# A change to a kernel

A Trainium2 kernel in raw Bass. Each change is traced through the code before it is run; then its result is given, and at the end why.

## The inputs

From the reference program:

~~~python
kernel_name = 'mk_conv_preact_d2_conv_nchw512_r4_e65bf3'
~~~

The reference program's inputs, by name, type and shape:

~~~text
x: float32 [32, 128, 56, 56]
L0_conv_w_offset: float32 [3, 1, 3]
L0_conv_w_deform: float32 [1, 1, 3]
L0_conv_b_deform: float32 [1]
L1_conv_k1_w: float32 [64, 128]
L1_conv_k1_b: float32 [64]
L1_conv_k1_g: float32 [64]
L1_conv_k1_be: float32 [64]
L1_conv_k1_m: float32 [64]
L1_conv_k1_v: float32 [64]
L1_conv_k2_w: float32 [64, 64]
L1_conv_k2_b: float32 [64]
L1_conv_k2_g: float32 [64]
L1_conv_k2_be: float32 [64]
L1_conv_k2_m: float32 [64]
L1_conv_k2_v: float32 [64]
L1_conv_q1_w: float32 [64, 128]
L1_conv_q1_b: float32 [64]
L1_conv_q1_g: float32 [64]
L1_conv_q1_be: float32 [64]
L1_conv_q1_m: float32 [64]
L1_conv_q1_v: float32 [64]
L1_conv_q2_w: float32 [64, 64]
L1_conv_q2_b: float32 [64]
L1_conv_q2_g: float32 [64]
L1_conv_q2_be: float32 [64]
L1_conv_q2_m: float32 [64]
L1_conv_q2_v: float32 [64]
L1_conv_v_w: float32 [64, 128]
L1_conv_v_b: float32 [64]
L1_conv_w_w: float32 [128, 64]
L1_conv_w_b: float32 [128]
~~~

## The kernel

This version passes the check below. Parts that the changes do not touch are left out, as marked.

~~~python
from contextlib import ExitStack
import concourse.bass as bass
from concourse import mybir
F32 = mybir.dt.float32
F32R = mybir.dt.float32r
I32 = mybir.dt.int32
ALU = mybir.AluOpType
ACT = mybir.ActivationFunctionType
P = 128
NIMG = 32
ROUND = 4
ROUNDS = (NIMG - 4) // ROUND
H = W = 56
HALO = 4
HD = 64
GN = 4
EPS = 1e-5
NEG = -1e30
LN3 = 1.0986122886681098
TAPS = 3
UNITS = 7
STRIPS = 7
SIDE = 8
UPIX = SIDE * SIDE
SPIX = UNITS * UPIX
CHUNKS = 8
BLOCKS = 8
PROWS = H + 2 * HALO
BPIX = PROWS * SIDE
PAIRS = 4
KEYS = 4 * UPIX
TILES = 25
BATCH = 448
RAWPIX = PROWS * W
RAWS = 4
RING = 5
EPAIRS = (TILES + 1) // 2
ESTRIPS = 4
BTYPES = 5
SCALE, TRANSPOSE, CONTEXT, FINAL = 1, 3, 5, 6
G_SLOT = [-10, -6, -3, 1, 4, 8, 11]
V_SLOT = [-8, -7, -4, -1, 4, 7, 10, 13]
STATS = {-5: (0,), -3: (1,), 0: (2,), 2: (3,), 3: (4,), 6: (5,), 8: (6,)}
LOAD = 15
CH = dict(aggr=10, c1=11, d1=12, c2=14, d3=15, p3=15, c3=19, d4=20, a4=21, p4=21, d6=24,
          a6=24, d7=25, p7=25, c4=27, d9=28, p9=28, c5=30, d11=31, p11=31, pw=33, c6=34, d13=35,
          pb=36)
CHAIN_READS = ((2, "d1"), (4, "d3"), (7, "d4"), (11, "d9"), (13, "d11"), (16, "d13"))
N_DG, N_PG, N_CG, N_AG = 16, 33 + 4 + 9, 6, 4
def half_tile(h):
    return divmod(h, UNITS)
def last_tile(s):
    return (UNITS * s + UNITS - 1) // 2
def special(t):
    return t < TILES - 1 and half_tile(2 * t)[0] != half_tile(2 * t + 1)[0]
class Image:
    def __init__(self, offset, register=None):
        self.offset, self.register = offset, register
    def __add__(self, n):
        return Image(self.offset + n, self.register)
    def exists(self):
        return self.register is not None or 0 <= self.offset < NIMG
    def parity(self):
        return self.offset % 2
    def index(self):
        return self.offset if self.register is None else self.register * ROUND + self.offset
class Event:
    def __init__(self, sem, per, step=1):
        self.sem, self.per, self.step = sem, per, step
        self.before, self.here = 0, 0
    def next(self, n=1):
        self.here += n
        return self.sem
    def count(self, m, k):
        return max(0, m.offset // self.step * self.per + k - self.before)
    def end_part(self, rounds):
        self.before += self.here * rounds
        self.here = 0
def lagged(n, t, lag):
    return (n, t - lag) if t >= lag else (n + -1, t - lag + TILES)
def slots(first, last, drain=0, register=None):
    for o in range(first, last + 1):
        for t in range(TILES):
            yield Image(o, register), t
    for t in range(drain):
        yield Image(last + 1, register), t
def build(nc, x, par, w1, w2, wv, wo, bo, bv, wg, out):
    with ExitStack() as ctx:
        def sb(name, shape, dt=F32):
            return ctx.enter_context(nc.sbuf_tensor(name, shape, dt))
        def sem(name):
            return ctx.enter_context(nc.semaphore(name))
# ... lines 93 to 95 left out
        band = sb("band", [P, TAPS, P])
        conv = sb("conv", [P, TAPS, P])
# ... lines 98 to 100 left out
        base_f = sb("base_f", [P, TAPS])
# ... lines 102 to 108 left out
        cells = sb("cells", [P, 4, KEYS])
# ... lines 110 to 122 left out
        wg_s = sb("wg_s", [P, 13])
# ... lines 124 to 129 left out
        wobv = sb("wobv", [P, P])
# ... lines 131 to 134 left out
        b1x = sb("b1x", [P, 2])
        yb_row = sb("yb_row", [P, P])
        xb_diag = sb("xb_diag", [P, P])
        d_row = sb("d_row", [P, P])
        r_row = sb("r_row", [P, P])
# ... lines 140 to 155 left out
        hat_sum = sb("hat_sum", [P, P])
        diag = sb("diag", [P, P])
        pooled_row = sb("pooled_row", [P, P])
        junk = sb("junk", [P, P])
        ps_s = [ctx.enter_context(nc.psum_tensor(f"ps_s{i}", [P, 512], F32)) for i in range(2)]
        ps_t = [ctx.enter_context(nc.psum_tensor(f"ps_t{i}", [P, 512], F32)) for i in range(2)]
        ps_o = [ctx.enter_context(nc.psum_tensor(f"ps_o{i}", [P, 512], F32)) for i in range(2)]
        ps_p = ctx.enter_context(nc.psum_tensor("ps_p", [P, 512], F32))
        ps_v = ctx.enter_context(nc.psum_tensor("ps_v", [P, 512], F32))
        def strip_of(m, s):
            return raw[:, m.offset % RAWS, HALO * W:(HALO + H) * W].rearrange(
                "p (r c) -> p r c", c=W)[:, :, SIDE * s:SIDE * (s + 1)]
# ... lines 168 to 179 left out
        N_ID = 2
        N_IOTA = N_ID + 1 + 4
        N_BAND = N_IOTA + 3 + 4
        events = []
        def event(name, per, step=1):
            events.append(Event(sem(name), per, step))
            return events[-1]
# ... lines 187 to 208 left out
        dg, pg, cg, ag = event("dg", N_DG), event("pg", N_PG), event("cg", N_CG), event("ag", N_AG)
        K_COPIES = [1, 1, 3, 1, 3, 1, 3]
        def copies(g):
            return 16 * sum(K_COPIES[i] for i in range(g % 2, g + 1, 2))
        def items_at(n, t):
            for m, rel in ((n, t), (n + 1, t - TILES)):
                if m.exists():
                    yield m, rel
        def chain_at(n, t):
            for m, rel in ((n + 1, t + TILES), (n + 2, t), (n + 3, t - TILES)):
                if m.exists():
                    yield m, rel
        D, SQ, VE, R, T0, PL, POS, ZS, EX, GATE, RG, M1, AV, D1, SQ1, VE1, R1, BM, M1G = (
            0, 1, 2, 3, 4, 5, 6, 9, 10, 11, 12, 13, 14, 15, 16, 17, 18, 19, 20)
        X_A, X_B, Y_A, Y_B = 24, 28, 32, 36
        def col(c, n=1):
            return g1[:, c:c + n]
        def images(first, last, drain=0, register=None):
            with nc.Block() as block:
# ... lines 228 to 231 left out
                    def weights():
                        sp.wait_ge(v_zero, 1)
                        for s, d in ((w1_s[:], w1), (w2_s[0:HD, 0:HD], w2[0:HD, :]), (w2_s[HD:P, HD:P], w2[HD:P, :]),
                                     (wv_s[:], wv), (wo_s[:], wo), (bo_s[:], bo), (bv_s[:], bv)):
                            sp.dma_start(s, d).then_inc(in_w, 16)
                    def load(m):
                        sp.wait_ge(stored[m.parity()].sem, stored[m.parity()].count(m + -4, 16))
                        sp.wait_ge(x_in[m.parity()].sem, x_in[m.parity()].count(m + -2, 16))
                        sp.dma_start(raw[:, m.offset % RAWS, HALO * W:(HALO + H) * W],
                                     x[m.index(), :, :]).then_inc(x_in[m.parity()].next(16), 16)
                    def store(m):
                        sp.wait_ge(o_done.sem, o_done.count(m, STRIPS))
                        sp.dma_start(out[m.index(), :, :],
                                     raw[:, m.offset % RAWS, HALO * W:(HALO + H) * W]
                                     ).then_inc(stored[m.parity()].next(16), 16)
# ... lines 247 to 259 left out
                    def values(m, s):
                        sp.wait_ge(v_done.sem, v_done.count(m, s + 3))
                        sp.wait_ge(v_copied.sem, v_copied.count(m, 32 * (s // 2)))
                        sp.dma_start(v[0:HD, s, :, :], v[HD:P, s - 1, :, :]).then_inc(v_copied.next(16), 16)
                        sp.dma_start(v[HD:P, s, :, :], v[0:HD, s + 1, :, :]).then_inc(v_copied.next(16), 16)
                    def slot(n, t):
                        if t == LOAD and (n + 3).exists():
                            load(n + 3)
                            if n.offset == first:
                                weights()
                        m, k = lagged(n, t, FINAL)
                        if k == TILES - 1 and m.exists():
                            store(m)
                        for m, rel in items_at(n, t):
                            for g, at in enumerate(G_SLOT):
                                if rel == at + 2:
                                    keys(m, g)
                            for s in (1, 3, 5):
                                if rel == V_SLOT[s + 2] + 1:
                                    values(m, s)
# ... lines 280 to 284 left out
                def _(pe):
# ... lines 286 to 303 left out
                    def transposed(n, t):
                        j = t // 2
                        o = ps_t[(EPAIRS * n.parity() + j) % 2]
                        pe.wait_ge(n_done.sem, n_done.count(n, t + 1))
                        if t % 2 == 0:
                            pe.wait_ge(eT_done.sem, eT_done.count(n, j - 1))
                        base = KEYS * (t % 2)
                        for i in range(2):
                            last = nc.tensor.transpose(
                                o[:, base:base + KEYS].rearrange("p (a s k) -> p s a k", a=2, s=2)[:, i],
                                e[:, t % RING, P * i:P * (i + 1)], ident[:])
                        last.then_inc(t_done.next(), 1)
# ... lines 316 to 332 left out
                                    o[:, UPIX * max(0, c - 1):UPIX * min(UNITS, c + 1)], v[:, s, c, :],
                                    eT[:, UPIX * (base + a):UPIX * (base + b)], start=(c == 0),
                                    stop=(c == CHUNKS - 1), skip_group_check=True)
                        last.then_inc(c_done.next(), 1)
                    def hidden(m, g):
                        if g == 0:
                            pe.wait_ge(dg.sem, dg.count(m, 14))
                            pe.wait_ge(pg.sem, pg.count(m, 37))
                        pe.wait_ge(q_done.sem, q_done.count(m, g))
                        pe.wait_ge(k_done.sem, k_done.count(m, g))
                        nc.tensor.matmul(ps_p[:, 0:SPIX].rearrange("p (r c) -> p r c", c=SIDE), w1x[:, m.parity(), :],
                                         strip_of(m, g), start=True, stop=True).then_inc(h_ps.next(), 1)
                    def query_and_key(m, g):
                        pe.wait_ge(h_done.sem, h_done.count(m, g + 1))
                        nc.tensor.matmul(ps_p[:, 0:SPIX], w2T[:], hid[:], start=True,
                                         stop=True).then_inc(qk_ps.next(), 1)
                    def values(m, b):
                        i = b // 2
# ... lines 351 to 353 left out
                        if held and (m + 2).exists():
                            pe.wait_ge(dg.sem, dg.count(m + 2, max(held)))
                        if (m + 1).exists():
                            held = [k for k, at in CHAIN_READS if CH[at] <= V_SLOT[b] + TILES]
                            pe.wait_ge(dg.sem, dg.count(m + 1, max(held, default=0)))
                        held = [k for k, at in CHAIN_READS if CH[at] <= V_SLOT[b] + 2 * TILES]
                        pe.wait_ge(dg.sem, dg.count(m, max(held)))
                        for j in range(4):
                            last = nc.tensor.matmul(ps_v[:, P * j:P * (j + 1)], xb[:, i, 4 * (b % 2) + j, :, :].rearrange("p h k -> p (h k)"),
                                                    wvox[:, m.parity(), :], start=True, stop=True)
                        last.then_inc(v_ps.next(), 1)
                    def chain(m, at):
                        if at in (CH["c1"], CH["c2"], CH["c3"], CH["c4"], CH["c5"], CH["c6"]):
# ... lines 367 to 369 left out
                            else:
                                banks = sum(v_at <= at for v_at in V_SLOT)
                                pe.wait_ge(v_done.sem, v_done.count(m + -2, banks))
                        def avg(k, src, ready, to):
                            pe.wait_ge(dg.sem, dg.count(m, ready))
                            nc.tensor.matmul(ps_v[:, to:to + 1], group_avg[:], src, start=True,
                                             stop=True).then_inc(cg.next(), 1)
                        if at == CH["c1"]:
                            pe.wait_ge(g_const, N_BAND)
                            avg(1, st[:, 0:1], 1, 0)
                        if at == CH["c2"]:
                            avg(2, col(SQ), 3, 1)
                        if at == CH["c3"]:
                            pe.wait_ge(pg.sem, pg.count(m, 7))
                            for k in range(TAPS):
                                nc.tensor.matmul(ps_v[:, 4 + k:5 + k], conv[:, k, :], col(PL), start=True, stop=True)
                            nc.tensor.matmul(ps_v[:, 8:8 + P], ones[:], diag[:], start=True, stop=True).then_inc(cg.next(), 1)
                        if at == CH["c4"]:
                            pe.wait_ge(pg.sem, pg.count(m, 20))
                            nc.tensor.matmul(ps_v[:, 2:3], group_avg[:], col(M1), start=True, stop=True).then_inc(cg.next(), 1)
                        if at == CH["c5"]:
                            avg(5, col(SQ1), 12, 3)
                        if at == CH["c6"]:
                            pe.wait_ge(pg.sem, pg.count(m, 35))
                            nc.tensor.matmul(ps_v[:, 0:1], w1T[:], col(Y_B + m.parity()), start=True, stop=True)
                            nc.tensor.matmul(ps_v[:, P:2 * P], yb_row[:], wvoT[:], start=True, stop=True)
                            nc.tensor.matmul(ps_v[:, 2 * P:3 * P], ones[:], xb_diag[:], start=True,
                                             stop=True).then_inc(cg.next(), 1)
                    def tables(t):
                        if t == CH["c2"] + 1:
                            pe.wait_ge(g_const, N_ID)
                            pe.wait_ge(v_w, 3)
                            nc.tensor.transpose(ps_p[:, 0:P], w1_s[:], ident[:])
                            nc.tensor.transpose(ps_p[:, P:2 * P], w2_s[:], ident[:])
                            nc.tensor.transpose(ps_p[:, 2 * P:3 * P], wo_s[:], ident[:]).then_inc(t_w, 1)
                        if t == CH["c3"] - 1:
                            pe.wait_ge(v_tab, 3)
                            pe.wait_ge(dg.sem, dg.count(Image(0), 4))
                            nc.tensor.matmul(ps_v[:, 0:P], wv_s[0:HD, :], woT[0:HD, :], start=True, stop=True)
                            nc.tensor.matmul(ps_v[:, P:2 * P], bv_row[0:HD, :], woT[0:HD, :], start=True,
                                             stop=True).then_inc(t_vo, 1)
                        if t == CH["c3"]:
                            pe.wait_ge(v_w, 12)
                            pe.wait_ge(v_tab, 5)
                    def slot(n, t):
                        if n.offset == first + 1:
                            tables(t)
                        if n.exists():
                            scores(n, t)
                        m, k = lagged(n, t, TRANSPOSE)
                        if m.exists():
                            transposed(m, k)
                        for m, rel in items_at(n, t):
                            for g, at in enumerate(G_SLOT):
                                if rel == at:
                                    hidden(m, g)
                            if rel in V_SLOT:
                                values(m, V_SLOT.index(rel))
                        m, k = lagged(n, t, CONTEXT)
                        if m.exists():
                            context(m, k)
                        for m, rel in items_at(n, t):
                            for g, at in enumerate(G_SLOT):
                                if rel == at + 1:
                                    query_and_key(m, g)
                        for m, at in chain_at(n, t):
                            chain(m, at)
# ... lines 437 to 439 left out
                def _(act):
# ... lines 441 to 447 left out
                    def exponentials(n, t):
                        i = t % RING
                        act.wait_ge(z_done.sem, z_done.count(n, t + 1))
                        act.wait_ge(rz_done.sem, rz_done.count(n, t + 1 - RING))
                        nc.scalar.activation(e[:, i, :], e[:, i, :], ACT.Exp, bias=zmin[:, i:i + 1], scale=-1.0,
                                             accum_out=zs[:, i:i + 1]).then_inc(e_done.next(), 1)
# ... lines 454 to 466 left out
                    def queries(m, g):
                        act.wait_ge(qk_ps.sem, qk_ps.count(m, g + 1))
                        act.wait_ge(s_done.sem, s_done.count(m + -1, last_tile(g) + 1))
                        src = ps_p[0:HD, 0:SPIX].rearrange("p (u k) -> p u k", k=UPIX)
                        first = UNITS * g // 2
                        for b in range(2):
                            units = range((b + g) % 2, UNITS, 2)
                            at = (UNITS * g + units[0]) // 2
                            last = nc.scalar.activation(
                                qq[HD * b:HD * (b + 1), at:at + len(units), UPIX * b:UPIX * (b + 1)],
                                src[:, units[0]:UNITS:2, :], ACT.Relu, bias=bn_t[0:HD, 1:2])
                        last.then_inc(q_done.next(), 1)
                    def keys(m, g):
                        act.wait_ge(qk_ps.sem, qk_ps.count(m, g + 1))
                        act.wait_ge(s_done.sem, s_done.count(m + -1, last_tile(min(g + 1, STRIPS - 1)) + 1))
                        a = kk[0:HD, g, HALO * SIDE + HALO:HALO * SIDE + HALO + 1]
                        to = bass.AP(a.tensor, a.offset, [list(a.ap[0]), [BPIX - HALO, 2], [SIDE, H], [1, HALO]])
                        src = ps_p[HD:P, 0:SPIX].rearrange("p (r h c) -> p h r c", h=2, c=HALO)
                        nc.scalar.activation(to, src, ACT.Relu, bias=bn_t[HD:P, 1:2]).then_inc(k_done.next(), 1)
                    def slot(n, t):
                        if n.exists():
                            exponentials(n, t)
                        m, k = lagged(n, t, TRANSPOSE)
                        if m.exists() and (k % 2 == 1 or k == TILES - 1):
                            copy(m, k // 2)
                        for m, rel in items_at(n, t):
                            for g, at in enumerate(G_SLOT):
                                if rel == at:
                                    act.wait_ge(h_ps.sem, h_ps.count(m, g + 1))
                                    act.wait_ge(qk_ps.sem, qk_ps.count(m, g))
                                    nc.scalar.activation(hid[:], ps_p[:, 0:SPIX], ACT.Relu,
                                                         bias=b1x[:, m.parity():m.parity() + 1]).then_inc(h_done.next(), 1)
                                if rel == at + 1:
                                    keys(m, g)
                                    queries(m, g)
                        for m, at in chain_at(n, t):
                            if at == CH["a4"]:
                                act.wait_ge(dg.sem, dg.count(m, 6))
                                act.wait_ge(pg.sem, pg.count((m + -1), 13))
                                for k in range(TAPS):
                                    nc.scalar.activation(hats[:, k, 0, :], iota_f[:], ACT.Abs, bias=col(POS + k),
                                                         scale=-1.0).then_inc(ag.next(), 1)
                            if at == CH["a6"]:
                                act.wait_ge(dg.sem, dg.count(m, 8))
                                nc.scalar.activation(col(EX), col(ZS), ACT.Exp, bias=nbd[:, 0:1],
                                                     scale=-1.0).then_inc(ag.next(), 1)
                    for n, t in slots(first, last, drain, register):
                        slot(n, t)
                @block.gpsimd
                def _(gp):
                    n = [0]
                    def done(instruction):
                        n[0] += 1
                        instruction.then_inc(g_const, 1)
                        gp.wait_ge(g_const, n[0])
# ... lines 522 to 542 left out
                    def bn(instruction):
                        k[0] += 1
                        instruction.then_inc(g_bn, 1)
                        gp.wait_ge(g_bn, k[0])
# ... lines 547 to 560 left out
                    def chain(m, at):
                        def steps(first, *instructions):
                            for i, make in enumerate(instructions):
                                gp.wait_ge(pg.sem, pg.count(m, first + i))
                                make().then_inc(pg.next(), 1)
                        def rsqrt(to, ve, t):
                            return (lambda: gp.tensor_tensor(to, ve, mhalf[:, 0:1], ALU.pow),
                                    lambda: gp.tensor_tensor(t, to, to, ALU.mult),
                                    lambda: gp.tensor_tensor(t, t, ve, ALU.mult),
                                    lambda: gp.tensor_scalar(t, t, -0.5, 1.5, ALU.mult, ALU.add),
                                    lambda: gp.tensor_tensor(to, to, t, ALU.mult))
                        if at == CH["p3"]:
                            gp.wait_ge(dg.sem, dg.count(m, 4))
                            steps(0, *rsqrt(col(R), col(VE), col(T0)),
                                  lambda: gp.tensor_tensor(col(PL), col(D), col(R), ALU.mult),
                                  lambda: gp.tensor_scalar(diag[:], ident[:], col(PL), None, ALU.mult))
                        if at == CH["p4"]:
                            gp.wait_ge(ag.sem, ag.count(m, 3))
                            def tap(k):
                                far, hat = hats[:, k, 0, :], hats[:, k, 1, :]
                                return (lambda: gp.tensor_scalar(hat, far, -1.0, 1.0, ALU.mult, ALU.add),
                                        lambda: gp.tensor_scalar(hat, hat, 0.0, wg_s[:, 9 + k:10 + k], ALU.max, ALU.mult))
                            steps(7, *tap(0), *tap(1), *tap(2),
                                  lambda: gp.tensor_tensor(hat_sum[:], hats[:, 0, 1, :], hats[:, 1, 1, :], ALU.add),
                                  lambda: gp.tensor_tensor(hat_sum[:], hat_sum[:], hats[:, 2, 1, :], ALU.add))
                        if at == CH["p7"]:
                            gp.wait_ge(dg.sem, dg.count(m, 10))
                            gp.wait_ge(o_done.sem, o_done.count(m + -4, STRIPS))
                            a = col(X_A + m.offset % RAWS)
                            steps(15,
                                  lambda: gp.tensor_tensor(col(RG), col(R), col(GATE), ALU.mult),
                                  lambda: gp.tensor_scalar(a, col(RG), 1.0, None, ALU.add),
                                  lambda: gp.tensor_tensor(col(T0), col(RG), col(D), ALU.mult),
                                  lambda: gp.tensor_tensor(col(AV), a, a, ALU.mult),
                                  lambda: gp.tensor_tensor(col(M1), col(T0), st[:, 0:1], ALU.add),
                                  lambda: gp.tensor_tensor(col(AV), col(AV), st[:, 1:2], ALU.mult),
                                  lambda: gp.tensor_tensor(col(M1G), st[:, 0:1], col(D), ALU.subtract),
                                  lambda: gp.tensor_tensor(col(M1G), col(M1G), col(RG), ALU.mult))
                        if at == CH["p9"]:
                            gp.wait_ge(dg.sem, dg.count(m, 11))
                            steps(23,
                                  lambda: gp.tensor_tensor(col(BM), col(D1), col(M1), ALU.subtract),
                                  lambda: gp.tensor_tensor(col(BM), col(BM), col(M1G), ALU.subtract),
                                  lambda: gp.tensor_tensor(col(X_B + m.parity()), bo_s[:], col(M1G), ALU.subtract))
                        if at == CH["p11"]:
                            gp.wait_ge(dg.sem, dg.count(m, 13))
                            steps(26, *rsqrt(col(R1), col(VE1), col(T0)),
                                  lambda: gp.tensor_tensor(col(Y_A + m.parity()), col(X_A + m.offset % RAWS), col(R1),
                                                           ALU.mult),
                                  lambda: gp.tensor_tensor(col(Y_B + m.parity()), col(BM), col(R1), ALU.mult))
                        if at == CH["pw"]:
                            i = m.parity()
# ... lines 613 to 617 left out
                                  lambda: gp.tensor_scalar(xb_diag[:], ident[:], col(X_B + i), None, ALU.mult),
                                  lambda: gp.tensor_scalar(w1x[:, i, :], w1T[:], col(Y_A + i), None, ALU.mult),
                                  lambda: gp.tensor_scalar(wvox[:, i, :], wvoT[:], col(Y_A + i), None, ALU.mult))
                        if at in range(CH["pb"], CH["pb"] + 3):
                            i, c = m.parity(), at - CH["pb"]
                            if c == 0:
                                gp.wait_ge(dg.sem, dg.count(m, 16))
                                gp.wait_ge(v_done.sem, v_done.count(m + -2, 2 * PAIRS))
                            wide = [P, 3, P]
                            steps(37 + 3 * c,
                                  lambda: gp.tensor_tensor(btmp[:], d_row[:].unsqueeze(1).to_broadcast(wide),
                                                           inside[:, c, :].unsqueeze(2).to_broadcast(wide), ALU.mult),
                                  lambda: gp.tensor_tensor(bias[:, i, c, 0:BTYPES:BTYPES - 1, :], btmp[:, 0:3:2, :],
# ... lines 631 to 633 left out
                    def spread(m, b):
                        i, half = divmod(b, 2)
                        if b == 0:
                            gp.wait_ge(x_in[m.parity()].sem, x_in[m.parity()].count(m, 16))
                        gp.wait_ge(v_ps.sem, v_ps.count(m + -1, 2 * i + 2))
                        first = HALO if b == 0 else 0
                        last = HALO if b == BLOCKS - 1 else SIDE
                        src = raw[:, m.offset % RAWS, :].rearrange("p (n r c) -> p n r c", r=SIDE, c=W)
                        at = SIDE * b - HALO
                        gp.tensor_copy(
                            xb[:, i, :, half, :].rearrange("p n (r c) -> p n r c", c=SIDE)[:, :, :, first:last],
                            src[:, :, :, at + first:at + last]).then_inc(xb_done.next(), 1)
                    def slot(n, t):
                        for m, at in chain_at(n, t):
                            chain(m, at)
                        for m, rel in items_at(n, t):
                            for b in range(BLOCKS):
                                if rel == V_SLOT[b // 2 * 2] - 6 + b % 2:
                                    spread(m, b)
# ... lines 653 to 655 left out
                def _(dve):
# ... lines 657 to 691 left out
                    def made(instruction):
                        steps[0] += 1
                        instruction.then_inc(v_mask, 1)
                        dve.wait_ge(v_mask, steps[0])
# ... lines 696 to 716 left out
                    def cross(k, a, op):
                        for i in range(2):
                            rows = a[:, 0, SIDE * i:SIDE * (i + 1)].unsqueeze(1).unsqueeze(3).to_broadcast(outer)
                            columns = a[:, 1, :].rearrange("p (h c) -> p h c", h=2).unsqueeze(2).to_broadcast(outer)
                            to = cells[:, k, P * i:P * (i + 1)].rearrange("p (h r c) -> p h r c", h=2, r=SIDE)
                            nc.vector.tensor_tensor(to, rows, columns, op).then_inc(v_mask, 1)
                            steps[0] += 1
# ... lines 724 to 733 left out
                    def tables(t):
                        if t == CH["d1"] + 1:
                            dve.wait_ge(g_bn, 12)
                            dve.wait_ge(in_w, 7 * 16)
                            nc.vector.tensor_scalar(w1_s[:], w1_s[:], bn_s[:, 0:1], None, ALU.mult).then_inc(v_w, 1)
                            nc.vector.tensor_scalar(w2_s[:], w2_s[:], bn_s[:, 1:2], None, ALU.mult).then_inc(v_w, 1)
                            nc.vector.tensor_scalar(bv_row[:], ones[:], bv_s[:, 0:1], None, ALU.mult).then_inc(v_w, 1)
                        if t == CH["d3"] + 1:
                            dve.wait_ge(g_const, N_BAND)
                            for k in range(TAPS):
                                nc.vector.tensor_scalar(conv[:, k, :], band[:, 0, :], wg_s[:, 3 * k:3 * k + 1], None,
                                                        ALU.mult).then_inc(v_w, 1)
                            for j in (1, 2):
                                dve.wait_ge(v_w, 3 + 3 * j)
                                for k in range(TAPS):
                                    nc.vector.scalar_tensor_tensor(conv[:, k, :], band[:, j, :],
                                                                   wg_s[:, 3 * k + j:3 * k + j + 1], conv[:, k, :],
                                                                   ALU.mult, ALU.add).then_inc(v_w, 1)
                            dve.wait_ge(t_w, 1)
                            nc.vector.tensor_copy(w1T[:], ps_p[:, 0:P]).then_inc(v_tab, 1)
                            nc.vector.tensor_copy(w2T[:], ps_p[:, P:2 * P]).then_inc(v_tab, 1)
                            nc.vector.tensor_copy(woT[:], ps_p[:, 2 * P:3 * P]).then_inc(v_tab, 1)
                        if t == CH["d3"] + 2:
                            dve.wait_ge(t_vo, 1)
                            nc.vector.tensor_copy(wvoT[:], ps_v[:, 0:P]).then_inc(v_tab, 1)
                            nc.vector.tensor_copy(wobv[:], ps_v[:, P:2 * P]).then_inc(v_tab, 1)
                            dve.wait_ge(v_tab, 5)
                    def masked(n, t):
                        i = t % RING
                        dve.wait_ge(s_done.sem, s_done.count(n, t + 1))
                        dve.wait_ge(t_done.sem, t_done.count(n, t + 1 - RING))
                        dve.wait_ge(e_done.sem, e_done.count(n, t + 1 - RING))
                        nc.vector.tensor_tensor_reduce(
                            e[:, i, :], ps_s[(TILES * n.parity() + t) % 2][:, 0:KEYS],
                            mask[:].rearrange("p s h a b -> p (s h a b)"), scale=-1.0, scalar=3e38,
                            op0=ALU.add, op1=ALU.min, accum_out=zmin[:, i:i + 1]).then_inc(z_done.next(), 1)
                    def reciprocals(n, t):
                        i = t % RING
                        dve.wait_ge(e_done.sem, e_done.count(n, t + 1))
                        nc.vector.reciprocal(rz[:, i:i + 1], zs[:, i:i + 1]).then_inc(rz_done.next(), 1)
                    def scaled(n, t):
                        i = t % RING
                        dve.wait_ge(rz_done.sem, rz_done.count(n, t + 1))
                        nc.vector.tensor_scalar(e[:, i, :], e[:, i, :], rz[:, i:i + 1], None,
                                                ALU.mult).then_inc(n_done.next(), 1)
                    def final(n, s):
                        dve.wait_ge(c_done.sem, c_done.count(n, last_tile(s) + 1))
                        to = strip_of(n, s)
                        nc.vector.scalar_tensor_tensor(
                            to, to, col(X_A + n.offset % RAWS),
                            ps_o[(STRIPS * n.parity() + s) % 2][:, 0:SPIX].rearrange("p (r c) -> p r c", c=SIDE),
                            ALU.mult, ALU.add).then_inc(o_done.next(), 1)
                    def values(m, b):
                        i = b // 2
                        dve.wait_ge(v_ps.sem, v_ps.count(m, b + 1))
                        if b % 2 == 0:
                            dve.wait_ge(c_done.sem, c_done.count(m + -1, last_tile(min(2 * i + 1, STRIPS - 1)) + 1))
                        if b == 0:
                            dve.wait_ge(pg.sem, pg.count(m, N_PG))
                        side = 0 if i == 0 else 2 if i == PAIRS - 1 else 1
                        nc.vector.tensor_tensor(v[:, 2 * i, 4 * (b % 2):4 * (b % 2) + 4, :],
                                                ps_v[:].rearrange("p (a b) -> p a b", b=P),
                                                bias[:, m.parity(), side, b % 2:b % 2 + 4, :],
                                                ALU.add).then_inc(v_done.next(), 1)
                    def chain(m, at):
                        def step(k, instruction):
                            instruction.then_inc(dg.next(), 1)
                            dve.wait_ge(dg.sem, dg.count(m, k))
                        for u in STATS.get(at, ()):
                            if u == 0:
                                dve.wait_ge(x_in[m.parity()].sem, x_in[m.parity()].count(m, 16))
                                dve.wait_ge(dg.sem, dg.count(m + -1, 1))
                            first = HALO * W + BATCH * u
                            nc.vector.bn_stats(stats[:, u, :], raw[:, m.offset % RAWS, first:first + BATCH]
                                               ).then_inc(bs_done.next(), 1)
                        if at == CH["aggr"]:
                            dve.wait_ge(bs_done.sem, bs_done.count(m, UNITS))
                            dve.wait_ge(dg.sem, dg.count(m, 0))
                            step(1, nc.vector.bn_aggr(st[:], stats[:].rearrange("p a b -> p (a b)")))
                        if at == CH["d1"]:
# ... lines 814 to 816 left out
                                                                   ALU.mult, ALU.add))
                        if at == CH["d3"]:
                            dve.wait_ge(cg.sem, cg.count(m, 2))
                            step(4, nc.vector.tensor_scalar(col(VE), ps_v[:, 1:2], EPS, None, ALU.add))
                        if at == CH["d4"]:
                            dve.wait_ge(cg.sem, cg.count(m, 3))
                            step(5, nc.vector.tensor_tensor(col(POS, 3), ps_v[:, 4:7], base_f[:], ALU.add))
                            step(6, nc.vector.tensor_scalar(col(POS, 3), col(POS, 3), 0.0, P - 1.0, ALU.max, ALU.min))
                            step(7, nc.vector.tensor_copy(pooled_row[:], ps_v[:, 8:8 + P]))
                        if at == CH["d6"]:
                            dve.wait_ge(pg.sem, pg.count(m, 15))
                            step(8, nc.vector.scalar_tensor_tensor(junk[:], pooled_row[:], 1.0, hat_sum[:],
                                                                   ALU.mult, ALU.mult, accum_out=col(ZS)))
                        if at == CH["d7"]:
                            dve.wait_ge(ag.sem, ag.count(m, 4))
                            step(9, nc.vector.tensor_scalar(col(EX), col(EX), 1.0, None, ALU.add))
                            step(10, nc.vector.reciprocal(col(GATE), col(EX)))
                        if at == CH["d9"]:
                            dve.wait_ge(cg.sem, cg.count(m, 4))
                            step(11, nc.vector.tensor_tensor(col(D1), col(M1), ps_v[:, 2:3], ALU.subtract))
                            dve.wait_ge(pg.sem, pg.count(m, 23))
                            step(12, nc.vector.scalar_tensor_tensor(col(SQ1), col(D1), col(D1), col(AV),
                                                                    ALU.mult, ALU.add))
                        if at == CH["d11"]:
                            dve.wait_ge(cg.sem, cg.count(m, 5))
                            step(13, nc.vector.tensor_scalar(col(VE1), ps_v[:, 3:4], EPS, None, ALU.add))
                        if at == CH["d13"]:
                            dve.wait_ge(cg.sem, cg.count(m, 6))
                            dve.wait_ge(h_done.sem, h_done.count(m + -2, STRIPS))
                            dve.wait_ge(pg.sem, pg.count(m + -1, N_PG))
                            step(14, nc.vector.tensor_tensor(b1x[:, m.parity():m.parity() + 1], ps_v[:, 0:1],
                                                             bn_t[:, 0:1], ALU.add))
                            step(15, nc.vector.tensor_tensor(d_row[:], ps_v[:, P:2 * P], wobv[:], ALU.add))
                            step(16, nc.vector.tensor_copy(r_row[:], ps_v[:, 2 * P:3 * P]))
                    def slot(n, t):
                        if n.offset == first + 1:
                            tables(t)
                        m, k = lagged(n, t, SCALE)
                        if m.exists():
                            reciprocals(m, k)
                        if n.exists():
                            masked(n, t)
                        if m.exists():
                            scaled(m, k)
                        for m, at in chain_at(n, t):
                            chain(m, at)
                        m, k = lagged(n, t, FINAL)
                        if m.exists():
                            for s in range(STRIPS):
                                if k == last_tile(s):
                                    final(m, s)
                        for m, rel in items_at(n, t):
                            if rel in V_SLOT:
                                values(m, V_SLOT.index(rel))
# ... lines 871 to 873 left out
def kernel(**inputs):
# ... lines 875 to 880 left out
    def stacked(top, bottom, layer):
        return _np.stack([_np.concatenate([a[f"{top}{layer}_{p}"], a[f"{bottom}{layer}_{p}"]])
                          for p in ("b", "g", "be", "m", "v")], axis=1)
# ... lines 884 to 896 left out
    args = [nc.dram_tensor(k, t.shape, _mybir.dt.from_np(t.dtype), kind="ExternalInput").ap()
            for k, t in arrays.items()]
    args.append(nc.dram_tensor("out_0_dram", (NIMG, P, H * W), _mybir.dt.float32, kind="ExternalOutput").ap())
# ... lines 900 to 903 left out
~~~

## The check

Each version is built for the chip and then run in the instruction-level simulator with its race detector on. The run must end, and the outputs must be finite and agree with the reference within bounds. A version can fail by a data race, a semaphore race, a deadlock, NaN or inf, wrong values, a read of memory that it has not written, or a refusal by the build. The simulator fills memory that was never written with NaN and refuses most reads of bytes that still belong to an earlier tile. The race detector takes semaphore waits and drains, with what follows from them, as order. Queue order serves between TensorE's matmuls and transposes, except in the row-tile case below; on another engine it does not order a compute instruction's write after an earlier compute instruction's read, whatever the distance. It also counts as data races, when nothing orders them, two engines on one PSUM bank and 32-partition quadrant, reads included; two matmuls from different row tiles of one tiling mode into one bank and quadrant; and two Pool instructions in which different Q7 cores both read or both write the same 16 partitions, the cores being counted from each operand's start partition. A wait on an engine's compute instruction covers its earlier compute instructions. Most reads of SBUF or PSUM bytes last written under another tensor's name are refused, padding included.

## Change 1, to the kernel above

~~~diff
--- before.py
+++ after.py
@@ -45,8 +45,8 @@
 CH = dict(aggr=10, c1=11, d1=12, c2=14, d3=15, p3=15, c3=19, d4=20, a4=21, p4=21, d6=24,
           a6=24, d7=25, p7=25, c4=27, d9=28, p9=28, c5=30, d11=31, p11=31, pw=33, c6=34, d13=35,
           pb=36)
-CHAIN_READS = ((2, "d1"), (4, "d3"), (7, "d4"), (11, "d9"), (13, "d11"), (16, "d13"))
-N_DG, N_PG, N_CG, N_AG = 16, 33 + 4 + 9, 6, 4
+CHAIN_READS = ((2, "d1"), (4, "d3"), (5, "d4"), (14, "d9"), (16, "d11"), (19, "d13"))
+N_DG, N_PG, N_CG, N_AG = 19, 33 + 4 + 9, 6, 4
 def half_tile(h):
     return divmod(h, UNITS)
 def last_tile(s):
@@ -336,7 +336,7 @@
                         last.then_inc(c_done.next(), 1)
                     def hidden(m, g):
                         if g == 0:
-                            pe.wait_ge(dg.sem, dg.count(m, 14))
+                            pe.wait_ge(dg.sem, dg.count(m, 17))
                             pe.wait_ge(pg.sem, pg.count(m, 37))
                         pe.wait_ge(q_done.sem, q_done.count(m, g))
                         pe.wait_ge(k_done.sem, k_done.count(m, g))
@@ -381,14 +381,12 @@
                             avg(2, col(SQ), 3, 1)
                         if at == CH["c3"]:
                             pe.wait_ge(pg.sem, pg.count(m, 7))
-                            for k in range(TAPS):
-                                nc.tensor.matmul(ps_v[:, 4 + k:5 + k], conv[:, k, :], col(PL), start=True, stop=True)
                             nc.tensor.matmul(ps_v[:, 8:8 + P], ones[:], diag[:], start=True, stop=True).then_inc(cg.next(), 1)
                         if at == CH["c4"]:
                             pe.wait_ge(pg.sem, pg.count(m, 20))
                             nc.tensor.matmul(ps_v[:, 2:3], group_avg[:], col(M1), start=True, stop=True).then_inc(cg.next(), 1)
                         if at == CH["c5"]:
-                            avg(5, col(SQ1), 12, 3)
+                            avg(5, col(SQ1), 15, 3)
                         if at == CH["c6"]:
                             pe.wait_ge(pg.sem, pg.count(m, 35))
                             nc.tensor.matmul(ps_v[:, 0:1], w1T[:], col(Y_B + m.parity()), start=True, stop=True)
@@ -501,13 +499,13 @@
                                     queries(m, g)
                         for m, at in chain_at(n, t):
                             if at == CH["a4"]:
-                                act.wait_ge(dg.sem, dg.count(m, 6))
+                                act.wait_ge(dg.sem, dg.count(m, 10))
                                 act.wait_ge(pg.sem, pg.count((m + -1), 13))
                                 for k in range(TAPS):
                                     nc.scalar.activation(hats[:, k, 0, :], iota_f[:], ACT.Abs, bias=col(POS + k),
                                                          scale=-1.0).then_inc(ag.next(), 1)
                             if at == CH["a6"]:
-                                act.wait_ge(dg.sem, dg.count(m, 8))
+                                act.wait_ge(dg.sem, dg.count(m, 11))
                                 nc.scalar.activation(col(EX), col(ZS), ACT.Exp, bias=nbd[:, 0:1],
                                                      scale=-1.0).then_inc(ag.next(), 1)
                     for n, t in slots(first, last, drain, register):
@@ -584,7 +582,7 @@
                                   lambda: gp.tensor_tensor(hat_sum[:], hats[:, 0, 1, :], hats[:, 1, 1, :], ALU.add),
                                   lambda: gp.tensor_tensor(hat_sum[:], hat_sum[:], hats[:, 2, 1, :], ALU.add))
                         if at == CH["p7"]:
-                            gp.wait_ge(dg.sem, dg.count(m, 10))
+                            gp.wait_ge(dg.sem, dg.count(m, 13))
                             gp.wait_ge(o_done.sem, o_done.count(m + -4, STRIPS))
                             a = col(X_A + m.offset % RAWS)
                             steps(15,
@@ -597,13 +595,13 @@
                                   lambda: gp.tensor_tensor(col(M1G), st[:, 0:1], col(D), ALU.subtract),
                                   lambda: gp.tensor_tensor(col(M1G), col(M1G), col(RG), ALU.mult))
                         if at == CH["p9"]:
-                            gp.wait_ge(dg.sem, dg.count(m, 11))
+                            gp.wait_ge(dg.sem, dg.count(m, 14))
                             steps(23,
                                   lambda: gp.tensor_tensor(col(BM), col(D1), col(M1), ALU.subtract),
                                   lambda: gp.tensor_tensor(col(BM), col(BM), col(M1G), ALU.subtract),
                                   lambda: gp.tensor_tensor(col(X_B + m.parity()), bo_s[:], col(M1G), ALU.subtract))
                         if at == CH["p11"]:
-                            gp.wait_ge(dg.sem, dg.count(m, 13))
+                            gp.wait_ge(dg.sem, dg.count(m, 16))
                             steps(26, *rsqrt(col(R1), col(VE1), col(T0)),
                                   lambda: gp.tensor_tensor(col(Y_A + m.parity()), col(X_A + m.offset % RAWS), col(R1),
                                                            ALU.mult),
@@ -621,7 +619,7 @@
                         if at in range(CH["pb"], CH["pb"] + 3):
                             i, c = m.parity(), at - CH["pb"]
                             if c == 0:
-                                gp.wait_ge(dg.sem, dg.count(m, 16))
+                                gp.wait_ge(dg.sem, dg.count(m, 19))
                                 gp.wait_ge(v_done.sem, v_done.count(m + -2, 2 * PAIRS))
                             wide = [P, 3, P]
                             steps(37 + 3 * c,
@@ -741,12 +739,12 @@
                         if t == CH["d3"] + 1:
                             dve.wait_ge(g_const, N_BAND)
                             for k in range(TAPS):
-                                nc.vector.tensor_scalar(conv[:, k, :], band[:, 0, :], wg_s[:, 3 * k:3 * k + 1], None,
+                                nc.vector.tensor_scalar(conv[:, k, :], band[:, TAPS - 1, :], wg_s[:, 3 * k:3 * k + 1], None,
                                                         ALU.mult).then_inc(v_w, 1)
                             for j in (1, 2):
                                 dve.wait_ge(v_w, 3 + 3 * j)
                                 for k in range(TAPS):
-                                    nc.vector.scalar_tensor_tensor(conv[:, k, :], band[:, j, :],
+                                    nc.vector.scalar_tensor_tensor(conv[:, k, :], band[:, TAPS - 1 - j, :],
                                                                    wg_s[:, 3 * k + j:3 * k + j + 1], conv[:, k, :],
                                                                    ALU.mult, ALU.add).then_inc(v_w, 1)
                             dve.wait_ge(t_w, 1)
@@ -820,34 +818,39 @@
                             step(4, nc.vector.tensor_scalar(col(VE), ps_v[:, 1:2], EPS, None, ALU.add))
                         if at == CH["d4"]:
                             dve.wait_ge(cg.sem, cg.count(m, 3))
-                            step(5, nc.vector.tensor_tensor(col(POS, 3), ps_v[:, 4:7], base_f[:], ALU.add))
-                            step(6, nc.vector.tensor_scalar(col(POS, 3), col(POS, 3), 0.0, P - 1.0, ALU.max, ALU.min))
-                            step(7, nc.vector.tensor_copy(pooled_row[:], ps_v[:, 8:8 + P]))
+                            step(5, nc.vector.tensor_copy(pooled_row[:], ps_v[:, 8:8 + P]))
+                            dve.wait_ge(ag.sem, ag.count(m + -1, 3))
+                            for k in range(TAPS):
+                                nc.vector.scalar_tensor_tensor(cells[:, k, 0:P], pooled_row[:], 1.0, conv[:, k, :], ALU.mult, ALU.mult,
+                                                               accum_out=col(POS + k)).then_inc(dg.next(), 1)
+                            dve.wait_ge(dg.sem, dg.count(m, 8))
+                            step(9, nc.vector.tensor_tensor(col(POS, 3), col(POS, 3), base_f[:], ALU.add))
+                            step(10, nc.vector.tensor_scalar(col(POS, 3), col(POS, 3), 0.0, P - 1.0, ALU.max, ALU.min))
                         if at == CH["d6"]:
                             dve.wait_ge(pg.sem, pg.count(m, 15))
-                            step(8, nc.vector.scalar_tensor_tensor(junk[:], pooled_row[:], 1.0, hat_sum[:],
+                            step(11, nc.vector.scalar_tensor_tensor(junk[:], pooled_row[:], 1.0, hat_sum[:],
                                                                    ALU.mult, ALU.mult, accum_out=col(ZS)))
                         if at == CH["d7"]:
                             dve.wait_ge(ag.sem, ag.count(m, 4))
-                            step(9, nc.vector.tensor_scalar(col(EX), col(EX), 1.0, None, ALU.add))
-                            step(10, nc.vector.reciprocal(col(GATE), col(EX)))
+                            step(12, nc.vector.tensor_scalar(col(EX), col(EX), 1.0, None, ALU.add))
+                            step(13, nc.vector.reciprocal(col(GATE), col(EX)))
                         if at == CH["d9"]:
                             dve.wait_ge(cg.sem, cg.count(m, 4))
-                            step(11, nc.vector.tensor_tensor(col(D1), col(M1), ps_v[:, 2:3], ALU.subtract))
+                            step(14, nc.vector.tensor_tensor(col(D1), col(M1), ps_v[:, 2:3], ALU.subtract))
                             dve.wait_ge(pg.sem, pg.count(m, 23))
-                            step(12, nc.vector.scalar_tensor_tensor(col(SQ1), col(D1), col(D1), col(AV),
+                            step(15, nc.vector.scalar_tensor_tensor(col(SQ1), col(D1), col(D1), col(AV),
                                                                     ALU.mult, ALU.add))
                         if at == CH["d11"]:
                             dve.wait_ge(cg.sem, cg.count(m, 5))
-                            step(13, nc.vector.tensor_scalar(col(VE1), ps_v[:, 3:4], EPS, None, ALU.add))
+                            step(16, nc.vector.tensor_scalar(col(VE1), ps_v[:, 3:4], EPS, None, ALU.add))
                         if at == CH["d13"]:
                             dve.wait_ge(cg.sem, cg.count(m, 6))
                             dve.wait_ge(h_done.sem, h_done.count(m + -2, STRIPS))
                             dve.wait_ge(pg.sem, pg.count(m + -1, N_PG))
-                            step(14, nc.vector.tensor_tensor(b1x[:, m.parity():m.parity() + 1], ps_v[:, 0:1],
+                            step(17, nc.vector.tensor_tensor(b1x[:, m.parity():m.parity() + 1], ps_v[:, 0:1],
                                                              bn_t[:, 0:1], ALU.add))
-                            step(15, nc.vector.tensor_tensor(d_row[:], ps_v[:, P:2 * P], wobv[:], ALU.add))
-                            step(16, nc.vector.tensor_copy(r_row[:], ps_v[:, 2 * P:3 * P]))
+                            step(18, nc.vector.tensor_tensor(d_row[:], ps_v[:, P:2 * P], wobv[:], ALU.add))
+                            step(19, nc.vector.tensor_copy(r_row[:], ps_v[:, 2 * P:3 * P]))
                     def slot(n, t):
                         if n.offset == first + 1:
                             tables(t)
~~~

### Trace

1. The diff, in order.
 - `CHAIN_READS` and `N_DG`: d4 goes from 7 to 5, d9/d11/d13 rise by 3, and `N_DG` becomes 19.
 - `hidden`: dg 14 becomes 17.
 - `c3`: three matmuls into ps_v columns 4..6 are removed; the one into 8:136 stays with its cg increment. `c5`: 12 becomes 15.
 - ACT `a4`: dg 6 becomes 10. `a6`: 8 becomes 11.
 - Pool `p7`, `p9`, `p11`, `pb`: 10, 11, 13, 16 become 13, 14, 16, 19.
 - DVE `tables`: `conv` is built with band index `TAPS - 1 - j`.
 - DVE `d4`: pooled_row copy first, a new ag wait, three products with `accum_out` into POS, output into `cells`, then base and clamp. The later steps are renumbered.

2. dg numbering per image. Steps 1 to 4 stay. Step 5 is the copy, the loop gives 6, 7, 8, then come 9 and 10 (POS), 11 (ZS), 12, 13 (EX, GATE), 14, 15 (D1, SQ1), 16 (VE1), 17, 18, 19 (b1x, d_row, r_row). The total is 19 = `N_DG`. For image 1 the clamp is 19 + 10 = 29, and for image 2 r_row is 57.

3. Consumers against that list. `hidden` needs b1x: 17. `c5` needs SQ1: 15. `a4` needs clamped POS: 10. `a6` needs ZS: 11. `p7` needs GATE: 13. `p9` needs D1: 14. `p11` needs VE1: 16. `pb` needs d_row and r_row: 19. `dg.count(Image(0), 4)` and the waits of `p3`, `c1` and `c2` use numbers below 5, which did not move. Parts of `chain`, `pw` among them, are left out; whether a dg number stands there cannot be seen. Every printed consumer matches.

4. Can a dg wait be met by different increments? The three loop instructions issue without waits between them, all from DVE. The next wait is `dg.count(m, 8)`, which needs all three. No printed wait asks for 6 or 7. PE's 5 is followed by DVE's own wait inside `step(5, ...)`, so increments 6 to 8 cannot stand in for it. One engine produces the whole sequence, so 8 has a single meaning.

5. ps_v after the removal. Columns 4..6 lose both writer (`c3`) and reader (old step 5) together. The remaining matmul covers 8 to 135, and step 5 reads `ps_v[:, 8:8 + P]`. Its increment makes cg 3 as before, with `N_CG` still 6. Its input `diag` is written by Pool's seventh step, and `pg.count(m, 7)` stays.

6. Is bank ps_v released too early by `(5, "d4")`? After step 5 DVE's part of the chain does not touch ps_v until `d9`. The three products read pooled_row and `conv`, both SBUF. `values` at V_SLOT -4, seen as 21 for the image four slots on, holds d4 (20 <= 21) and so waits for dg 5, past the only read. `c4` waits on pg 20, which follows p7's wait on dg 13, later still. A PE write cannot meet that DVE read.

7. Does DVE read `conv` before it is written? `tables` writes it at t = 16 of n = first + 1, the slot group in which image 0 runs d4 at t = 20. DVE waits v_w 6 and 9 but not 12 in the printed lines. The Trainium skill's Vector page warns that the flush does not make a same-engine read after write safe, so a wait is needed. PE at t = 19 runs `pe.wait_ge(v_w, 12)` at the head of its slot, before `chain` issues c3's matmul; DVE's `cg.count(m, 3)` waits on that matmul. So cg 3 implies v_w 12. DVE's own `dve.wait_ge(v_tab, 5)` also waits on later DVE instructions and covers the earlier ones. Later images only read `conv`.

8. Is the orientation right? Old: POS_k[q] = sum over p of conv[p,k,q] * PL[p]. New: POS_k[p] = sum over c of pooled_row[p,c] * conv[p,k,c], with pooled_row[p,c] = PL[c], since ones.T times diag copies the diagonal to every row. The new `conv` must be the transpose of the old one. If band j is an identity displaced by j - 1, its transpose is band 2 - j. The first pass uses index 2 with wg 3k, j = 1 uses index 1, j = 2 uses index 0: precisely the reversal. The construction of `band` is left out; its name and three taps agree with displaced diagonals, whose clipped edges transpose consistently. wg_s scalars were already applied per row to a band, so a row-independent tap weight is what both versions need for a convolution.

9. `cells` as scratch: [P, 4, KEYS], KEYS = 256; `cells[:, k, 0:P]` for k = 0..2 is in range and disjoint. Its earlier user is the mask construction, where `cross` writes it on DVE. Could a mask read still be pending? The mask readers' lines are left out. For reads on DVE issued before the slots, d4 follows DVE's own dg 1 and 4 waits on later DVE instructions, which cover them. Image m+1's products overwrite image m's after dg 8 of image m was waited. Nothing printed reads `cells` after the mask.

10. POS hazards. POS is 6..8, ZS is 9, so the outputs do not overlap other columns. ACT of image m-1 reads POS as bias in three activations; `ag.count(m + -1, 3)` covers the third. For image 0 the target is -4 + 3, clamped to 0, and there is no earlier reader. For image 1 it is 3. a4 of the previous image stands a whole image period earlier and depends on its own dg 10, so no cycle forms. POS is then read at step 9 after dg 8, and step 10 in place after 9.

11. pooled_row: its last reader for m-1 was the product with hat_sum, now step 11, which DVE waited for by its own `step`. The products read it after step 5's wait. `scalar_tensor_tensor` with immediate 1.0, two [P, P] SBUF tensors from partition 0 and a [P, 1] accumulator has exactly the form of the ZS step, which delivers a sum. Its operands share a start quadrant, so the different-quadrant hang does not arise.

12. Removed PE reads: PL and `conv` have fewer readers, so no rewrite of them loses protection. PE's remaining v_w 12 wait is harmless and still supplies the link in step 7.

13. Weighing. No fault is found. The riskiest new access is DVE's read of `conv`, closed by `pe.wait_ge(v_w, 12)` before the matmul behind cg 3. Residual doubt lies in the unseen construction of `band`, which would show as wrong values, and the unseen mask reads of `cells`. The forecast is a pass.

Verdict before the run: it passes the check (chance of passing: 88 in 100).

### Result

The version passed the check. It also gave the right result on a Trainium2 chip.

## Why change 1 passed

A near version failed with a data race:

~~~text
RaceCondition: Single-core race (core 0)
WRITE(junk) without proper synchronization with prior op WRITE(junk) which is DVE instruction #78, but this WRITE is only synchronized with DVE instructions through #77.
Prior Instruction I-23892 : DVE TensorScalarPtr wait:S[ag]>=0 out=[dt.float32@junk_set:[[128, 128], [1, 128]], dt.float32@g1_set+6:[[48, 128], [1, 1]]] in=[dt.float32@pooled_row_set:[[128, 128], [1, 128]], 1, dt.float32@conv_set:[[384, 128], [1, 128]]] op0=AluOpType.mult reverse0=False op1=AluOpType.mult reverse1=False apply_transpose=False is_tensor_scalar_addr=False is_scalar_tensor_tensor=True is_tensor_tensor_scan=False negate_second_output=False  update:S[dg]++1
[cut]
~~~

From that version to this one:

~~~diff
--- before.py
+++ after.py
@@ -387,5 +387,5 @@
                             nc.tensor.matmul(ps_v[:, 2:3], group_avg[:], col(M1), start=True, stop=True).then_inc(cg.next(), 1)
                         if at == CH["c5"]:
-                            avg(5, col(SQ1), 12, 3)
+                            avg(5, col(SQ1), 15, 3)
                         if at == CH["c6"]:
                             pe.wait_ge(pg.sem, pg.count(m, 35))
@@ -822,5 +822,5 @@
                             dve.wait_ge(ag.sem, ag.count(m + -1, 3))
                             for k in range(TAPS):
-                                nc.vector.scalar_tensor_tensor(junk[:], pooled_row[:], 1.0, conv[:, k, :], ALU.mult, ALU.mult,
+                                nc.vector.scalar_tensor_tensor(cells[:, k, 0:P], pooled_row[:], 1.0, conv[:, k, :], ALU.mult, ALU.mult,
                                                                accum_out=col(POS + k)).then_inc(dg.next(), 1)
                             dve.wait_ge(dg.sem, dg.count(m, 8))
~~~

The change puts three DVE products in a row with only `.then_inc(dg.next(), 1)` between them; the single `dve.wait_ge(dg.sem, dg.count(m, 8))` comes after the last. So no two of them may write the same bytes. `cells[:, k, 0:P]` keeps them apart: k = 0, 1, 2 selects three different blocks, and `accum_out=col(POS + k)` three different columns.

In the near version all three wrote `junk[:]`. The message names a WRITE of `junk` against a prior WRITE of `junk`, DVE instruction #78. I-23892 writes `g1_set+6`, which is `POS + 0`, so it is the k = 0 product. The later write is cut; likely it is the k = 1 product. "Only synchronized with DVE instructions through #77" fits the wait inside step 5, the last own-engine wait before the loop. The deciding rule comes from the message: issue order on DVE does not order two writes.

The near version also kept `avg(5, col(SQ1), 12, 3)`. There 12 is the EX addition and SQ1 is step 15, so PE's read of SQ1 was likely unordered too (not run). The passing version waits for 15.

The products' read of `conv` is safe: cg 3 follows `pe.wait_ge(v_w, 12)`, and `dve.wait_ge(v_tab, 5)` covers the earlier `conv` writes.

The trace in hindsight. The forecast was right. Step 9 decided it with "in range and disjoint": blocks k = 0..2, 128 of 256 columns each. It gave the fact without naming write against write as the risk; step 13 ranked the `conv` read higher. Step 3 recounted SQ1 to 15 correctly.

Step 6 is false in "the image four slots on": V_SLOT -4 + TILES 25 = 21 belongs to image m + 1, the next image. Its conclusion, dg 5, stands.

Step 8 guessed that `band` holds displaced diagonals, and step 9 left unseen mask reads of `cells` open; the pass settles both for the simulator's check, and the chip's right result agrees. Step 3's unseen part of `pw` raised no failure.

Step 12's "fewer readers" holds for PL only: `conv` lost three PE reads and gained three DVE reads. Nothing printed rewrites `conv` after `tables`, so the step's conclusion stands.

To carry over. When a change issues several DVE instructions with one wait after the last, check that every output differs between them, including a full-size result that nobody reads beside its `accum_out`. When steps are inserted in a counted chain, recount every consumer's number.
